# A change to a kernel

A Trainium2 kernel in raw Bass. Each change is traced through the code before it is run; then its result is given, and at the end why.

## The inputs

From the reference program:

~~~python
kernel_name = 'mk_seq_preln_d2_jaxref_r4_5a1958'
~~~

The reference program's inputs, by name, type and shape:

~~~text
L0_attn_x: float32 [2, 2048, 256]
L0_attn_Wq: float32 [256, 256]
L0_attn_Wk: float32 [256, 256]
L0_attn_Wv: float32 [256, 256]
L0_attn_Wa: float32 [256, 512]
L0_attn_Wg: float32 [256, 256]
L0_attn_Wo: float32 [256, 256]
L0_attn_gn_scale: float32 [256]
L0_attn_gn_bias: float32 [256]
L0_attn_ln1_scale: float32 [256]
L0_attn_ln1_bias: float32 [256]
L0_attn_W1: float32 [256, 1024]
L0_attn_b1: float32 [1024]
L0_attn_W2: float32 [1024, 256]
L0_attn_b2: float32 [256]
L0_attn_ln2_scale: float32 [256]
L0_attn_ln2_bias: float32 [256]
L0_ffn_gate_kernel: float32 [256, 64]
L0_ffn_w0: float32 [64, 256, 512]
L0_ffn_w1: float32 [64, 256, 512]
L0_ffn_wo: float32 [64, 512, 256]
L1_attn_norm_weight: float32 [256]
L1_attn_in_proj_w: float32 [1024, 256]
L1_attn_conv_w: float32 [512, 4]
L1_attn_conv_b: float32 [512]
L1_attn_x_proj_w: float32 [48, 512]
L1_attn_dt_proj_w: float32 [512, 16]
L1_attn_dt_proj_b: float32 [512]
L1_attn_A_log: float32 [512, 16]
L1_attn_D: float32 [512]
L1_attn_out_proj_w: float32 [256, 512]
L1_ffn_w_router: float32 [16, 256]
L1_ffn_gate_up_proj: float32 [16, 256, 1024]
L1_ffn_down_proj: float32 [16, 512, 256]
L1_ffn_w_gate: float32 [512, 256]
L1_ffn_w_up: float32 [512, 256]
L1_ffn_w_down: float32 [256, 512]
~~~

## The kernel

This version passes the check below. Parts that the changes do not touch are left out, as marked.

~~~python
import math
from contextlib import ExitStack
import concourse.bass as bass
from concourse import mybir
F32 = mybir.dt.float32
BF16 = mybir.dt.bfloat16
I32 = mybir.dt.int32
U32 = mybir.dt.uint32
ALU = mybir.AluOpType
ACT = mybir.ActivationFunctionType
AX = mybir.AxisListType
P = 128
T = 4096
D = 256
KD = D // P
BATCH = 2
BT = 512
NB = T // BT
SB = NB // BATCH
TPB = BT // P
# ... lines 21 to 23 left out
class Chain:
    def __init__(self, engine, sem, base=0):
        self.engine, self.sem, self.base, self.n = engine, sem, base, 0
    def mark(self, ins):
        self.n += 1
        ins.then_inc(self.sem, 1)
        return self.n
    def wait(self, n):
        self.engine.wait_ge(self.sem, self.base + n)
    def link(self, ins):
        self.wait(self.mark(ins))
def rsqrt(nc, chain, out, v, tmp):
    V = nc.vector
# ... lines 37 to 44 left out
    V = nc.vector
# ... lines 46 to 57 left out
NORM_STEPS = 2 * TPB + 1 + 2 + 3 * 4
class Memory:
    def __init__(self, nc, stack, tag):
        self.nc, self.stack, self.tag, self.sems = nc, stack, tag, []
    def sb(self, name, shape, dt=F32):
        return self.stack.enter_context(self.nc.sbuf_tensor(f"{self.tag}_{name}", shape, dt))
    def ps(self, name, shape, dt=F32):
        return self.stack.enter_context(self.nc.psum_tensor(f"{self.tag}_{name}", shape, dt))
# ... lines 66 to 74 left out
def gate_loop(nc, x_in, w_proj, XN, YS, SG, SUMS, ident, routes):
    TURN = 2.0 * math.pi * (1.0 - 2.0 ** -23)
    AR, AI_, K_, V_, Q_, G_ = range(6)
    SEQ = [(AR, 0), (AI_, 0), (AR, 1), (AI_, 1), (K_, 0), (V_, 0), (K_, 1), (V_, 1), (Q_, 0), (G_, 0), (Q_, 1), (G_, 1)]
    RING = 6
    slot = {fc: n for n, fc in enumerate(SEQ)}
    with ExitStack() as stack:
        m_ = Memory(nc, stack, "gl")
        W = m_.sb("w", [P, KD, 6 * D])
        XNB = m_.sb("xnb", [P, TPB, D])
        XT = m_.sb("xt", [P, KD, BT])
# ... lines 86 to 97 left out
        bank = [m_.ps(f"bank{i}", [P, BT]) for i in range(RING)]
# ... lines 99 to 106 left out
        with nc.Block() as block:
# ... lines 108 to 134 left out
            def _(pe):
# ... lines 136 to 139 left out
                def turn(i):
                    pe.wait_ge(s["xn_done"], i * TPB + TPB)
                    for j in range(TPB):
                        for c in range(KD):
                            mm = pe.transpose(pT[:, c, j * P:(j + 1) * P], XNB[:, j, c * P:(c + 1) * P], ident[:])
                    mm.then_inc(s["xt_raw"], 1)
                def project(i):
                    pe.wait_ge(s["xt_done"], i * KD + KD)
                    for n, (f, c) in enumerate(SEQ):
                        pe.wait_ge(bank_free[n % RING], i * 2 + (n // RING + 1))
                        for k in range(KD):
                            mm = pe.matmul(bank[n % RING][:], W[:, k, f * D + c * P:f * D + (c + 1) * P], XT[:, k],
# ... lines 152 to 159 left out
            def _(act):
                act.wait_ge(s["consts"], 3)
                A_ = nc.scalar.activation
# ... lines 163 to 168 left out
                def body(i, more):
# ... lines 170 to 181 left out
                    for c in range(KD):
                        act.wait_ge(s["m2_done"], i * KD + (c + 1))
                        A_(MAG[:, c], SQR[:, c], ACT.Sqrt).then_inc(s["mag_done"], 1)
# ... lines 185 to 187 left out
                    for c in range(KD):
                        act.wait_ge(s["t_done"], i * KD + (c + 1))
                        A_(PHI[:, c], TAN[:, c], ACT.Arctan).then_inc(s["atan_done"], 1)
                    for c in range(KD):
                        act.wait_ge(proj[Q_], i * KD + (c + 1))
                        A_(QS[:, c], bank_of(Q_, c), ACT.Copy).then_inc(free_of(Q_, c), 1)
                        act.wait_ge(proj[G_], i * KD + (c + 1))
                        A_((SG[:, c, i * BT:(i + 1) * BT] if isinstance(i, int) else SG[:, c, bass.ds(i * BT, BT)]), bank_of(G_, c), ACT.Silu).then_inc(free_of(G_, c), 1)
                    for c in range(KD):
                        act.wait_ge(s["turn_done"], i * KD + (c + 1))
                        A_(ABR[:, c], WR[:, c], ACT.Abs).then_inc(s["abs_done"], 1)
                        A_(SN[:, c], WR[:, c], ACT.Sin, scale=TURN)
                        act.wait_ge(s["abs_done"], i * KD + (c + 1))
                        A_(CS[:, c], ABR[:, c], ACT.Sin, scale=-TURN, bias=quarter[:]).then_inc(s["trig_done"], 1)
# ... lines 202 to 209 left out
            def _(dve):
                V = nc.vector
                pre = Chain(dve, s["pre"])
# ... lines 213 to 235 left out
                PER = 22 * KD
                def body(i, more):
# ... lines 238 to 264 left out
                    for c in range(KD):
# ... lines 266 to 269 left out
                        V.tensor_tensor_scan(UI[:, c], A[:, c], T2[:, c], c_u[:, c, 1:2], ALU.mult, ALU.add)\
                            .then_inc(s["u_done"], 1)
# ... lines 272 to 299 left out
def gate_ffn(nc, g, X, YS, SG, SUMS, ident):
    F = 4 * D
    FC = F // P
    with ExitStack() as stack:
        m_ = Memory(nc, stack, "gf")
# ... lines 305 to 310 left out
        AB = m_.sb("ab", [P, NB, KD, 2])
        Z = m_.sb("z", [P, KD, BT])
        XB = m_.sb("xb", [P, TPB, D])
        R, R2, X1N, X1, O2N = (m_.sb(n, [P, TPB, D]) for n in ("r", "r2", "x1n", "x1", "o2n"))
        XT, H = m_.sb("xt", [P, KD, BT]), m_.sb("h", [P, FC, BT])
# ... lines 316 to 320 left out
        s = {n: m_.sem(n) for n in ("gn_loaded", "wo_loaded", "loaded", "group_done", "st_done", "mean_done", "steps", "z_steps", "z_done", "wo_done",
# ... lines 322 to 325 left out
        with nc.Block() as block:
            @block.sync
            def _(sp):
# ... lines 329 to 333 left out
                for name in rows:
                    sp.dma_start(rows[name][:], g[name].partition_broadcast(P)).then_inc(s["loaded"], 16)
# ... lines 336 to 343 left out
            def _(pool):
# ... lines 345 to 352 left out
                pool.wait_ge(s["loaded"], LOADED)
# ... lines 354 to 377 left out
            def _(pe):
# ... lines 379 to 384 left out
                def wo(i):
                    pe.wait_ge(s["z_done"], i * KD + KD)
                    for j in range(TPB):
                        for k in range(KD):
                            mm = pe.matmul(pO[:, j], Z[:, k, j * P:(j + 1) * P], WO[:, k], start=(k == 0), stop=(k == KD - 1))
                        mm.then_inc(s["wo_done"], 1)
                def turn(i):
                    pe.wait_ge(s["x1_done"], i + 1)
                    for c in range(KD):
                        for j in range(TPB):
                            mm = pe.transpose(pTf[:, c, j * P:(j + 1) * P], X1[:, j, c * P:(c + 1) * P], ident[:])
                    mm.then_inc(s["xt_raw"], 1)
                def ffn(i):
                    pe.wait_ge(s["xt_done"], i * KD + KD)
                    for f in range(FC):
                        pe.wait_ge(s["h_free"], i * FC + (f + 1))
                        for k in range(KD):
                            mm = pe.matmul(pH[f % 2][:], W1[:, k, f * P:(f + 1) * P], XT[:, k], start=(k == 0), stop=(k == KD - 1))
                        mm.then_inc(s["h_ready"], 1)
                    pe.wait_ge(s["h_free"], i * FC + (FC + 2))
                    pe.wait_ge(s["o2n_done"], i * TPB + TPB)
                    for j in range(TPB):
                        for f in range(FC):
                            mm = pe.matmul(pW[:, j], H[:, f, j * P:(j + 1) * P], W2[:, f], start=(f == 0), stop=(f == FC - 1))
                        mm.then_inc(s["w2_done"], 1)
                pe.wait_ge(s["wo_loaded"], 16)
                wo(0)
                pe.wait_ge(s["loaded"], LOADED)
# ... lines 413 to 419 left out
            def _(act):
                act.wait_ge(s["loaded"], LOADED)
                def copy_xt(i):
                    act.wait_ge(s["xt_raw"], i + 1)
                    for c in range(KD):
                        nc.scalar.activation(XT[:, c], pTf[:, c], ACT.Copy).then_inc(s["xt_done"], 1)
# ... lines 426 to 436 left out
            def _(dve):
                V = nc.vector
                pre = Chain(dve, s["steps"])
# ... lines 440 to 451 left out
                pre.link(V.tensor_scalar(VAR[:], VAR[:], 1.0, 1e-6, ALU.mult, ALU.add))
                rsqrt(nc, pre, RS[:], VAR[:], TMP[:])
                gs = gns[:].unsqueeze(1).to_broadcast([P, BATCH, KD])
                gb = gnb[:].unsqueeze(1).to_broadcast([P, BATCH, KD])
                pre.link(V.tensor_tensor(RS[:], RS[:], gs, ALU.mult))
                pre.link(V.tensor_tensor(SQ[:], f_(0), RS[:], ALU.mult))
                pre.link(V.tensor_tensor(SQ[:], gb, SQ[:], ALU.subtract))
                for n, src in ((0, RS), (1, SQ)):
                    pre.link(V.tensor_copy(AB[:, :, :, n].rearrange("p (b s) c -> p b s c", b=BATCH),
                                           src[:].unsqueeze(2).to_broadcast([P, BATCH, SB, KD])))
                def z(i):
                    scale = lambda c, n: AB[:, bass.ds(i, 1), c, n] if not isinstance(i, int) else AB[:, i:i + 1, c, n]
                    for c in range(KD):
                        pre_z = V.tensor_scalar(Z[:, c], YS[:, c, bass.ds(i * BT, BT)], scale(c, 0), scale(c, 1), ALU.mult, ALU.add)
                        pre_z.then_inc(s["z_steps"], 1)
                        dve.wait_ge(s["z_steps"], i * KD + (c + 1))
                        V.tensor_tensor(Z[:, c], Z[:, c], SG[:, c, bass.ds(i * BT, BT)], ALU.mult).then_inc(s["z_done"], 1)
                def norm(i, base, psum, psum_done, residual, buf, out, out_done):
                    ch = Chain(dve, s["steps"], base)
# ... lines 471 to 479 left out
                PER = TPB + NORM_STEPS
# ... lines 481 to 487 left out
                n0 = pre.n
# ... lines 489 to 491 left out
                with dve.Fori(1, NB - 1) as i:
                    dve.wait_ge(s["x1_done"], i)
                    first(i, (i * 2 - 1) * PER + n0)
                    z(i + 1)
                    second(i - 1, (i * 2) * PER + n0)
                dve.wait_ge(s["x1_done"], NB - 1)
                first(NB - 1, (2 * NB - 3) * PER + n0)
                second(NB - 2, (2 * NB - 2) * PER + n0)
                second(NB - 1, (2 * NB - 1) * PER + n0)
        m_.clear()
class Routing:
    def __init__(self, nc, stack, tag, experts, k, width, out=None):
        m_ = Memory(nc, stack, tag)
        self.E, self.K, self.width = experts, k, width
        self.tiles = (T * k + experts * (P - 1)) // P
        self.tiles += -self.tiles % 4
        self.room = T // P
        self.weight = m_.sb("weight", [P, NT, k])
        self.expert = m_.sb("expert", [1, P], I32)
        self.token, self.place = m_.sb("token", [P, P], I32), m_.sb("place", [P, P], I32)
        self.direct = out is not None
        self.lists = nc.dram_tensor(f"{tag}_lists", (experts * self.room + P, 2 * P), I32).ap()
        self.rows = nc.dram_tensor(f"{tag}_rows", (T + P, width), F32).ap()
        self.ys = out if self.direct else nc.dram_tensor(f"{tag}_ys", (T * k, D), F32).ap()
        self.listed = [m_.sem(f"listed{h}") for h in range(2)]
        self.fetched = m_.sem("fetched")
        self.rows_loaded, self.stored = [m_.sem(f"rows_loaded{n}") for n in range(8)], [m_.sem(f"stored{n}") for n in range(4)]
def route(nc, tag, X, gate, r, ident, shared=None):
    E, K = r.E, r.K
    FS = 512 // P
    with ExitStack() as stack:
        m_ = Memory(nc, stack, tag)
        G = m_.sb("gate", [P, KD, E])
        iota_i, iota = m_.sb("iota_i", [P, E], I32), m_.sb("iota", [P, E])
        part_i, part = m_.sb("part_i", [P, 1], I32), m_.sb("part", [P, 1])
        tri, ones = m_.sb("tri", [P, P], BF16), m_.sb("ones", [P, P], BF16)
        onef = m_.sb("onef", [P, E])
        entry = m_.sb("entry", [P, NT, K, 2], I32)
# ... lines 530 to 532 left out
        XN, XT = two("xn", [P, TPB, D]), two("xt", [P, KD, BT])
        SL = two("sl", [P, TPB, K], I32)
        V8, I8 = m_.sb("v8", [P, TPB, 8]), m_.sb("i8", [P, TPB, 8], U32)
        IDX, RK = m_.sb("idx", [P, TPB, K]), m_.sb("rk", [P, TPB, K])
# ... lines 537 to 542 left out
        LIST_I = m_.sb("list_i", [P, 1], I32)
        LST, LF = m_.sb("lst", [P, P, 2], I32), m_.sb("lf", [P, 2, P])
        pT = m_.ps("pT", [P, KD, BT])
        pL, pR = m_.ps("pL", [P, BT]), m_.ps("pR", [P, BT])
        pLt = pL[:, 0:TPB * E].rearrange("p (t e) -> p t e", e=E)
        pRt = pR[:, 0:(TPB + 1) * E].rearrange("p (t e) -> p t e", e=E)
        names = ["loaded", "consts", "pre", "steps", "pool_steps", "xn_done", "xw_done", "xt_raw", "xt_done", "logits_done",
                 "max_done", "index_done", "dif_done", "exp_done", "onehot_done", "rank_done", "slots_ready",
                 "owner_done", "owner_turned", "list_done", "list_turned", "split_done", "x_stored"]
        if shared:
            SW = [m_.sb(f"sw{n}", [P, KD, 512]) for n in range(2)]
            SD = m_.sb("sd", [P, FS, D])
            SIL, IN = m_.sb("sil", [P, 2, BT]), m_.sb("in", [P, FS, BT])
            pG, pU = m_.ps("pG", [P, 2, BT]), m_.ps("pU", [P, 2, BT])
            pS = pT[:].rearrange("p c (t d) -> p (c t) d", d=D)
# ... lines 558 to 562 left out
        def wait(engine, name, value):
            if value > 0:
                engine.wait_ge(s[name], value)
        with nc.Block() as block:
            @block.sync
            def _(sp):
                sp.dma_start(G[:], gate.rearrange("(k p) e -> p k e", p=P)).then_inc(s["loaded"], 16)
                if shared:
                    for dst, src in zip(SW, shared):
                        sp.dma_start(dst[:], src.rearrange("(k p) n -> p k n", p=P)).then_inc(s["loaded"], 16)
                    sp.dma_start(SD[:], shared[2].rearrange("(k p) n -> p k n", p=P)).then_inc(s["loaded"], 16)
                rows = r.rows[0:T].rearrange("(b t p) w -> b p t w", p=P, t=TPB)
                for b in range(NB):
                    sp.wait_ge(s["xw_done" if shared else "xn_done"], (b + 1) * TPB)
                    sp.dma_start(rows[b, :, :, 0:D], XN[b % 2][:]).then_inc(rows_stored[b % 2], 16)
                    if shared:
                        sp.wait_ge(s["shared_added"], b + 2)
                        sp.dma_start(rows[b, :, :, D:2 * D], X[:, b * TPB:(b + 1) * TPB]).then_inc(s["x_stored"], 16)
# ... lines 581 to 613 left out
            def _(pe):
                pe.wait_ge(s["consts"], 1)
                pe.wait_ge(s["loaded"], LOADED)
                if shared:
                    pe.sem_inc(s["shared_added"], 1)
                def turn(b):
# ... lines 620 to 623 left out
                    for c in range(KD):
                        for j in range(TPB):
                            mm = pe.transpose(pT[:, c, j * P:(j + 1) * P], XN[b % 2][:, j, c * P:(c + 1) * P], ident[:])
                    mm.then_inc(s["xt_raw"], 1)
                turn(0)
                for b in range(NB):
# ... lines 630 to 632 left out
                    for j in range(TPB):
                        for k in range(KD):
                            mm = pe.matmul(pLt[:, j], XT[b % 2][:, k, j * P:(j + 1) * P], G[:, k], start=(k == 0), stop=(k == KD - 1))
                    mm.then_inc(s["logits_done"], 1)
# ... lines 637 to 640 left out
                    if shared:
                        for f in range(FS):
                            if f >= 2:
                                pe.wait_ge(s["inner_done"], b * FS + (f - 1))
                            for w, out in zip(SW, (pG, pU)):
                                for k in range(KD):
                                    mm = pe.matmul(out[:, f % 2], w[:, k, f * P:(f + 1) * P], XT[b % 2][:, k], start=(k == 0), stop=(k == KD - 1))
                            mm.then_inc(s["gate_up"], 1)
                    pe.wait_ge(s["onehot_done"], b * TPB + TPB)
                    for j in range(TPB + 1):
                        pe.matmul(pRt[:, j], ident[:], COUNT[:], start=True, stop=False)
                        for q in range(j):
                            mm = pe.matmul(pRt[:, j], ones[:], OH[:, q], start=False, stop=(j == TPB and q == TPB - 1))
                        if j < TPB:
                            mm = pe.matmul(pRt[:, j], tri[:], OH[:, j], start=False, stop=True)
                    mm.then_inc(s["rank_done"], 1)
                    if shared:
# ... lines 658 to 660 left out
                        for j in range(TPB):
                            for f in range(FS):
                                mm = pe.matmul(pS[:, j], IN[:, f, j * P:(j + 1) * P], SD[:, f], start=(f == 0), stop=(f == FS - 1))
                        mm.then_inc(s["shared_done"], 1)
                pe.wait_ge(s["owner_done"], 1)
                pe.matmul(pL[0:1, 0:P], OWNER[:], ident[:], start=True, stop=True).then_inc(s["owner_turned"], 1)
                pe.wait_ge(s["split_done"], 2)
                for w in range(2):
                    mm = pe.transpose(pR[:, w * P:(w + 1) * P], LF[:, w], ident[:])
                mm.then_inc(s["list_turned"], 1)
            @block.scalar
            def _(act):
                def copy_xt(b):
                    act.wait_ge(s["xt_raw"], b + 1)
                    wait(act, "logits_done", b - 1)
                    for c in range(KD):
                        nc.scalar.activation(XT[b % 2][:, c], pT[:, c], ACT.Copy).then_inc(s["xt_done"], 1)
                copy_xt(0)
                for b in range(NB):
                    if b < NB - 1:
                        copy_xt(b + 1)
                    if shared:
                        for f in range(FS):
                            act.wait_ge(s["gate_up"], b * FS + (f + 1))
                            nc.scalar.activation(SIL[:, f % 2], pG[:, f % 2], ACT.Silu).then_inc(s["silu_done"], 1)
                        act.wait_ge(s["dif_done"], b + 1)
                        nc.scalar.activation(EX[:, b * TPB:(b + 1) * TPB], DIF[:, b * TPB:(b + 1) * TPB], ACT.Exp).then_inc(s["exp_done"], 1)
                if not shared:
                    act.wait_ge(s["dif_done"], NB)
                    nc.scalar.activation(EX[:], DIF[:], ACT.Exp).then_inc(s["exp_done"], 1)
            @block.vector
            def _(dve):
                V = nc.vector
                pre = Chain(dve, s["pre"])
# ... lines 695 to 707 left out
                def choose(b):
# ... lines 709 to 724 left out
                    for j in range(TPB):
                        out = OH[:, j] if K == 1 else OH0[:, j]
                        ins = V.tensor_scalar(out, iota[:], IDX[:, j, 0:1], None, ALU.is_equal)
                        if K == 1:
                            ins.then_inc(s["onehot_done"], 1)
# ... lines 730 to 736 left out
                def weigh(b):
                    a, e = b * TPB, (b + 1) * TPB
                    dve.wait_ge(s["exp_done"], b + 1)
# ... lines 740 to 745 left out
                def place(b):
# ... lines 747 to 784 left out
                if not shared:
                    dve.wait_ge(s["exp_done"], 1)
# ... lines 787 to 797 left out
                V.tensor_copy(r.place[:], pR[:, P:2 * P]).then_inc(s["list_done"], 1)
        m_.clear()
def expert_tiles(nc, tag, r, w_all, ident):
    BUF = 4
    FS = 512 // P
    N = r.tiles
    W = r.width
    TURN, AHEAD = 8, 6
    assert N % TURN == 0 and TURN % BUF == 0
    with ExitStack() as stack:
        m_ = Memory(nc, stack, tag)
# ... lines 809 to 812 left out
        WD = [w[:, 2 * KD * 512:].rearrange("p (f n) -> p f n", n=D) for w in WA]
        XR, Y = ring("xr", [P, W], TURN), ring("y", [P, D])
        XT, SIL, IN = ring("xt", [P, KD, P], 2), ring("sil", [P, FS, P], 2), ring("in", [P, FS, P], 2)
# ... lines 816 to 819 left out
        class Tile:
            def __init__(self, q, b):
                self.q, self.b, self.two, self.w = q, b, b % 2, b % BUF
                self.t = q * TURN + b
                self.use = q * (TURN // BUF) + b // BUF
# ... lines 825 to 828 left out
        def steps(engine, body):
# ... lines 830 to 836 left out
        with nc.Block() as block:
# ... lines 838 to 867 left out
            def _(pe):
                def turn(t):
                    pe.wait_ge(x_loaded[t.b], t.q * 16 + 16)
                    for k in range(KD):
                        mm = pe.transpose(pT[t.two][:, k * P:(k + 1) * P], XR[t.b][:, k * P:(k + 1) * P], ident[:])
                    mm.then_inc(s["xt_raw"], 1)
                def up(t):
                    pe.wait_ge(s["xt_done"], t.t + 1)
                    pe.wait_ge(w_loaded[t.w], t.use * 16 + 16)
                    for w, out, done in ((WG, pG, "gate_done"), (WU, pU, "up_done")):
                        for f in range(FS):
                            for k in range(KD):
                                mm = pe.matmul(out[t.two][:, f * P:(f + 1) * P], w[t.w][:, k, f * P:(f + 1) * P],
                                               XT[t.two][:, k], start=(k == 0), stop=(k == KD - 1))
                        mm.then_inc(s[done], 1)
                def down(t):
# ... lines 884 to 886 left out
                    for f in range(FS):
                        mm = pe.matmul(pY[t.two][:, 0:D], IN[t.two][:, f], WD[t.w][:, f], start=(f == 0), stop=(f == FS - 1))
                    mm.then_inc(s["down_done"], 1)
# ... lines 890 to 899 left out
            def _(act):
# ... lines 901 to 904 left out
                def step(t, first, last):
# ... lines 906 to 910 left out
                    nc.scalar.activation(SIL[t.two][:].rearrange("p f t -> p (f t)"), pG[t.two][:], ACT.Silu)\
                        .then_inc(s["silu_done"], 1)
                copy_xt(Tile(0, 0))
                steps(act, step)
            @block.vector
            def _(dve):
                def copy_y(t):
# ... lines 918 to 920 left out
                    if r.direct:
                        nc.vector.tensor_tensor(Y[t.w][:], XR[t.b][:, D:2 * D], pY[t.two][:, 0:D], ALU.add).then_inc(s["y_done"], 1)
                    else:
                        nc.vector.tensor_scalar(Y[t.w][:], pY[t.two][:, 0:D], 1.0, None, ALU.mult).then_inc(s["y_done"], 1)
# ... lines 925 to 933 left out
                steps(dve, step)
                copy_y(Tile(N // TURN - 1, TURN - 1))
        m_.clear()
def state_space(nc, g, X, r, ident):
    DI = 2 * D
    CI = DI // P
    N = 16
    TAPS = 4
    RING = 4
    GROUP = 4
    GROUPS = N // GROUP
    with ExitStack() as stack:
        m_ = Memory(nc, stack, "ss")
        WI, WO = m_.sb("wi", [P, KD, 2 * DI]), m_.sb("wo", [P, CI, D])
        WX, WT = m_.sb("wx", [P, CI, P]), m_.sb("wt", [N, DI])
        norm_w = m_.sb("norm_w", [P, KD])
        conv_w, conv_b, dt_b, skip = m_.sb("conv_w", [P, CI, TAPS]), m_.sb("conv_b", [P, CI]), m_.sb("dt_b", [P, CI]), m_.sb("skip", [P, CI])
        DECAY = m_.sb("decay", [P, CI, N])
        SEL = m_.sb("sel", [P, N], BF16)
        stats, mv = m_.sb("stats", [P, NT, 6]), m_.sb("mv", [P, NT, 2])
        rstd, tmp, var, rms, shift = (m_.sb(n, [P, NT]) for n in ("rstd", "tmp", "var", "rms", "shift"))
# ... lines 955 to 963 stand in the diff
        ROWS, BC2 = m_.sb("rows", [64, BT]), m_.sb("bc2", [P, BT], BF16)
        c_h = m_.sb("c_h", [P, N, CI])
        c_rows = nc.dram_tensor("ss_c_rows", (NB, N, BT), F32).ap()
# ... lines 967 to 974 stand in the diff
        c_loaded = [m_.sem(f"c_loaded{h}") for h in range(2)]
        starts_at = lambda b: b % SB == 0
        bank = lambda b, c: y[:, c] if b == 0 else Q[:]
        def wait(engine, name, value):
            if value > 0:
                engine.wait_ge(s[name], value)
        with nc.Block() as block:
            @block.sync
            def _(sp):
# ... lines 984 to 987 left out
                for dst, src in ((WI, g["in_w"]), (WO, g["out_w"]), (WX, g["xp_w"])):
                    sp.dma_start(dst[:], src.rearrange("(k p) n -> p k n", p=P)).then_inc(s["loaded"], 16)
                sp.dma_start(WT[:], g["dt_w"]).then_inc(s["loaded"], 16)
                for dst, name in ((DECAY, "A_log"), (conv_w, "conv_w")):
                    sp.dma_start(dst[:], g[name].rearrange("(c p) n -> p c n", p=P)).then_inc(s["loaded"], 16)
                for dst, name in ((norm_w, "norm_weight"), (conv_b, "conv_b"), (dt_b, "dt_b"), (skip, "skip")):
                    sp.dma_start(dst[:], g[name].rearrange("(c p) -> p c", p=P), allow_slow_non_contiguous=True)\
                        .then_inc(s["loaded"], 16)
                for b in range(1, NB):
                    fetch(b)
                def store_rows(b):
                    wait(sp, "bc1_done", b + 1)
# ... lines 1000 to 1018 left out
            def _(pool):
                pool.memset(SEL[:], 0.0).then_inc(s["sel_steps"], 1)
                for part in range(1, 4):
                    pool.wait_ge(s["sel_steps"], part)
                    pool.affine_select(out=SEL[:], in_=SEL[:], compare_op=ALU.not_equal, fill=1.0, base=-32 * part,
                                       pattern=[[-1, N]], channel_multiplier=1).then_inc(s["sel_steps"], 1)
                PER = 6
                def low_part(b, half):
# ... lines 1027 to 1029 left out
                    wait(pool, "exp_done", b + 1)
# ... lines 1031 to 1033 left out
                def step_size(b, half):
                    part = slice(2 * half, 2 * half + 2)
                    u, ln, x = DT[b % 2][:, part], LN1[:, part], XC[b % 2][:, part]
# ... lines 1037 to 1040 left out
                def gate(b):
                    wait(pool, "zs_done", b + 1)
                    for c in range(CI):
                        wait(pool, "skip_done", b * CI + (c + 1))
                        pool.tensor_tensor(DTX[b % 2][:, c], DTX[b % 2][:, c], ZS[:, c], ALU.mult).then_inc(s["yz_done"], 1)
                for b in range(NB):
                    prep, tail = b < NB - 1, b > 0
                    for n in range(N):
# ... lines 1049 to 1051 left out
                        if prep and not starts_at(b + 1):
                            pool.tensor_copy(c_h[:, n, :], h[:, :, BT - 1]).then_inc(s["carried"], 1)
                            wait(pool, "carried", (b - b // SB) * N + n + 1)
                        pool.wait_ge(c_loaded[q % 2], 16 * (q // 2 + 1))
                        pool.tensor_tensor(h[:], h[:], CS[q % 2][:, n % GROUP].unsqueeze(1).to_broadcast([P, CI, BT]), ALU.mult)\
# ... lines 1057 to 1059 left out
                        if prep and n in (10, 11):
                            low_part(b + 1, n - 10)
                        if prep and n in (12, 13):
# ... lines 1063 to 1065 left out
            def _(pe):
                pe.wait_ge(s["loaded"], LOADED)
                pe.wait_ge(s["sel_steps"], 4)
                def project(out, w, col, rhs, chunks):
                    for k in range(chunks):
                        mm = pe.matmul(out, w[:, k, col:col + P], rhs[:, k], start=(k == 0), stop=(k == chunks - 1))
                    return mm
                def turn(b, c):
                    if c == 0:
                        wait(pe, "h_done", b * TPB + TPB)
                        wait(pe, "z_done", (b - 1) * CI)
                    else:
                        wait(pe, "ht_done", b * KD + c)
                    for j in range(TPB):
                        mm = pe.transpose(Q[:, j * P:(j + 1) * P], HN[:, j, c * P:(c + 1) * P], ident[:])
                    mm.then_inc(s["t_raw"], 1)
                def x_part(b, c):
# ... lines 1083 to 1090 stand in the diff
                    elif b < NB - 1:
                        wait(pe, "u_done", (b + 2) * CI)
                    else:
# ... lines 1094 to 1100 stand in the diff
                def dt_proj(b, c):
                    if b == 0:
                        wait(pe, "bc1_done", 1)
                    elif c == 0:
                        wait(pe, "bc_done", b + 1)
                    else:
                        wait(pe, "u_done", b * CI + c)
                    pe.matmul(bank(b, c), WT[:, c * P:(c + 1) * P], ROWS[0:N, :], start=True, stop=True).then_inc(s["dt_raw"], 1)
                def spread(b, n):
                    wait(pe, "bc_done", b + 1)
# ... lines 1111 to 1113 left out
                def add_up(b, n):
                    wait(pe, "pr_done", b * N + n + 1)
                    if n == 0 and b == 0:
                        wait(pe, "u_done", CI)
                    elif n == 0:
                        wait(pe, "skip_done", b * CI)
                    for c in range(CI):
                        mm = pe.matmul(y[:, c], ident[:], H[n % RING][:, c], start=(n == 0), stop=(n == N - 1))
                    mm.then_inc(s["summed"], 1)
                def out_part(b, half):
# ... lines 1124 to 1130 stand in the diff
                        wait(pe, "out_done", b * 2 + 1)
                    for j in range(2):
                        t = (half * 2 + j) * P
                        for c in range(CI):
                            mm = pe.matmul(Q[:, j * D:(j + 1) * D], DTX[b % 2][:, c, t:t + P], WO[:, c], start=(c == 0), stop=(c == CI - 1))
                    mm.then_inc(s["out_raw"], 1)
                turn(0, 0)
# ... lines 1138 to 1144 stand in the diff
                spread(0, 0)
                for b in range(NB):
                    prep, tail = b < NB - 1, b > 0
                    for n in range(N):
                        if n < N - 1:
                            spread(b, n + 1)
                        elif prep:
                            spread(b + 1, 0)
                        if prep and n == 0:
                            turn(b + 1, 0)
                        if prep and n in (1, 2, 3, 4):
# ... lines 1156 to 1158 left out
                        if prep and n == 7:
                            x_proj(b + 1)
                        if prep and n in (8, 9):
                            dt_proj(b + 1, 2 * n - 16)
                        if n in (11, 12):
                            z_part(b, 2 * n - 22)
                        if n >= 2:
# ... lines 1166 to 1171 stand in the diff
                            dt_proj(b + 1, 2 * n - 15)
                        if n in (11, 12):
                            z_part(b, 2 * n - 21)
                add_up(NB - 1, N - 2)
                add_up(NB - 1, N - 1)
                out_part(NB - 1, 0)
                out_part(NB - 1, 1)
            @block.scalar
            def _(act):
# ... lines 1181 to 1186 stand in the diff
                    wait(act, "t_raw", b * KD)
                    wait(act, "dt_done", b * 2)
                    for j in range(TPB):
                        t = b * TPB + j
                        A_(HN[:, j], X[:, t], ACT.Identity, scale=rstd[:, t:t + 1], bias=shift[:, t:t + 1]).then_inc(s["h_done"], 1)
                def copy_ht(b, c):
                    wait(act, "t_raw", b * KD + (c + 1))
# ... lines 1194 to 1207 stand in the diff
                    A_(BC[b % 2][:], Q[:], ACT.Copy)
                    A_(ROWS[:], Q[0:64], ACT.Copy).then_inc(s["bc1_done"], 1)
                def copy_dt(b, c):
                    wait(act, "out_raw", b * 2 - 2)
                    wait(act, "dt_raw", b * CI + (c + 1))
                    q = bank(b, c)
                    A_(DTX[b % 2][:, c], q, ACT.Abs, bias=dt_b[:, c:c + 1])
                    A_(DT[b % 2][:, c], q, ACT.Relu, bias=dt_b[:, c:c + 1]).then_inc(s["u_done"], 1)
                def exponential(b):
                    wait(act, "u_done", b * CI + CI)
                    A_(DTX[b % 2][:], DTX[b % 2][:], ACT.Exp, scale=-1.0).then_inc(s["exp_done"], 1)
                def logarithm(b):
                    wait(act, "exp_done", b + 1)
                    wait(act, "dt_done", b * 2)
                    A_(LN1[:], DTX[b % 2][:], ACT.Ln, bias=1.0).then_inc(s["ln_done"], 1)
                def copy_z(b, c):
                    wait(act, "yz_done", b * CI)
                    wait(act, "z_raw", b * CI + (c + 1))
                    A_(ZS[:, c], Q[:], ACT.Copy).then_inc(s["z_done"], 1)
                def silu_z(b):
                    wait(act, "z_done", b * CI + CI)
                    A_(ZS[:], ZS[:], ACT.Silu).then_inc(s["zs_done"], 1)
                def decays(b, n):
                    wait(act, "dt_done", b * 2 + 2)
                    wait(act, "scanned", (b * N + n - 1) * 2)
                    for c in range(CI):
                        ins = A_(DA[n % 2][:, c], DT[b % 2][:, c], ACT.Exp, scale=DECAY[:, c, n:n + 1])
                    ins.then_inc(s["da_done"], 1)
                normalise(0)
                copy_ht(0, 0)
# ... lines 1238 to 1244 stand in the diff
                exponential(0)
                logarithm(0)
                wait(act, "added", (RING + 3) * TPB)
                decays(0, 0)
                for b in range(NB):
                    prep, tail = b < NB - 1, b > 0
                    for n in range(N):
                        if prep and n == 0:
# ... lines 1253 to 1260 stand in the diff
                            wait(act, "added", NB * TPB)
                        if n < N - 1:
                            decays(b, n + 1)
# ... lines 1264 to 1269 stand in the diff
                        if prep and n == 9:
                            exponential(b + 1)
                        if prep and n == 10:
                            logarithm(b + 1)
                        if n in (11, 12):
                            copy_z(b, 2 * n - 22)
                            copy_z(b, 2 * n - 21)
                        if n == 13:
                            silu_z(b)
                        if prep and n == N - 1:
                            decays(b + 1, 0)
            @block.vector
# ... lines 1282 to 1288 stand in the diff
                        t = b * TPB + j
                        V.scalar_tensor_tensor(X[:, t], Y[b][:, j, 0], r.weight[:, t, 0:1], X[:, t], ALU.mult, ALU.add)\
                            .then_inc(s["half_added"], 1)
                    for j in range(TPB):
                        t = b * TPB + j
                        wait(dve, "half_added", t + 1)
                        V.scalar_tensor_tensor(X[:, t], Y[b][:, j, 1], r.weight[:, t, 1:2], X[:, t], ALU.mult, ALU.add)\
                            .then_inc(s["added"], 1)
                def row_stats(first, count):
# ... lines 1298 to 1300 left out
                    norm_stats(nc, pre, lambda j: X[:, a + j], stats[:, a:b], mv[:, a:b], d, t, 1e-5, var=v)
                    pre.link(V.tensor_tensor(v, v, d, ALU.mult))
                    pre.link(V.tensor_tensor(v, v, d, ALU.mult))
                    rsqrt(nc, pre, q, v, t)
                    pre.link(V.tensor_tensor(q, q, v, ALU.mult))
                    pre.link(V.tensor_scalar(q, q, 1e-5, None, ALU.add))
                    pre.link(V.reciprocal(t, q))
                    pre.link(V.tensor_tensor(d, d, t, ALU.mult))
                    V.scalar_tensor_tensor(shift[:, a:b], mv[:, a:b, 0], -1.0, d, ALU.mult, ALU.mult).then_inc(s["stats_ready"], 1)
                def first_steps():
                    ch = Chain(dve, s["tail"])
                    for half in range(2):
                        part = slice(2 * half, 2 * half + 2)
                        e, u = DTX[0][:, part], DT[0][:, part]
                        wait(dve, "exp_done", 1)
                        ch.link(V.tensor_scalar(REST, e, 1.0, 1.0, ALU.add, ALU.subtract))
                        ch.link(V.tensor_tensor(REST, e, REST, ALU.subtract))
                        ch.link(V.tensor_tensor(u, u, REST, ALU.add))
                    for half in range(2):
                        part = slice(2 * half, 2 * half + 2)
                        u = DT[0][:, part]
                        wait(dve, "ln_done", 1)
# ... lines 1323 to 1341 stand in the diff
                    ch.link(V.tensor_scalar(BC2[:], Q[:], 1.0, None, ALU.mult))
                    V.tensor_scalar(bc[2 * 32:3 * 32], Q[2 * 32:3 * 32], 1.0, None, ALU.mult)
                    V.tensor_tensor(bc[3 * 32:], Q[3 * 32:], BC2[3 * 32:], ALU.subtract).then_inc(s["bc_done"], 1)
                def add_skip(b):
                    wait(dve, "summed", b * N + N)
                    for c in range(CI):
                        V.scalar_tensor_tensor(DTX[b % 2][:, c], XC[b % 2][:, c], skip[:, c:c + 1], y[:, c], ALU.mult, ALU.add)\
                            .then_inc(s["skip_done"], 1)
                def add_out(b, half):
                    wait(dve, "out_raw", b * 2 + (half + 1))
                    x = X[:, b * TPB + 2 * half:b * TPB + 2 * half + 2]
                    V.tensor_tensor(x, x, Q[:].rearrange("p (t d) -> p t d", d=D), ALU.add).then_inc(s["out_done"], 1)
                def half_step(b, n, half):
# ... lines 1355 to 1359 left out
                    V.tensor_tensor(DBU[:], DTX[b % 2][:, part], bB[:].unsqueeze(1).to_broadcast([P, 2, BT]), ALU.mult)\
# ... lines 1361 to 1364 left out
                    for c in (2 * half, 2 * half + 1):
                        first = 0.0 if starts_at(b) else c_h[:, n, c:c + 1]
                        ins = V.tensor_tensor_scan(H[n % RING][:, c], DA[n % 2][:, c], DBU[:, c % 2], first, ALU.mult, ALU.add)
                    ins.then_inc(s["scanned"], 1)
                add_experts(0)
                row_stats(0, 1)
                dve.wait_ge(s["loaded"], LOADED)
                dve.wait_ge(s["decay_done"], 1)
# ... lines 1373 to 1382 stand in the diff
                for b in range(NB):
                    prep, tail = b < NB - 1, b > 0
                    for n in range(N):
# ... lines 1386 to 1393 stand in the diff
                            split_bc(b + 1)
                        half_step(b, n, 1)
                add_skip(NB - 1)
                add_out(NB - 1, 0)
                add_out(NB - 1, 1)
        m_.clear()
def build(nc, g, out):
    with ExitStack() as stack:
        m_ = Memory(nc, stack, "all")
        ident = m_.sb("ident", [P, P])
        X = m_.sb("x", [P, NT, D])
        r0, r1 = Routing(nc, stack, "moe0", 64, 2, D), Routing(nc, stack, "moe1", 16, 1, 2 * D, out)
        with ExitStack() as inner:
            m_ = Memory(nc, inner, "attn")
            YS, SG = m_.sb("ys", [P, KD, T]), m_.sb("sg", [P, KD, T])
            SUMS = m_.sb("sums", [P, NB * KD * 4])
            gate_loop(nc, g["x"], g["w_proj"], X, YS, SG, SUMS, ident, (r0, r1))
            gate_ffn(nc, g, X, YS, SG, SUMS, ident)
        route(nc, "route0", X, g["router0"], r0, ident)
        expert_tiles(nc, "experts0", r0, g["w_all0"], ident)
        state_space(nc, g, X, r0, ident)
        route(nc, "route1", X, g["router1"], r1, ident, shared=(g["sh_gate"], g["sh_up"], g["sh_down"]))
        expert_tiles(nc, "experts1", r1, g["w_all1"], ident)
def mamba_layout(inputs):
# ... lines 1418 to 1420 left out
    return {"in_w": L("in_proj_w").T, "out_w": L("out_proj_w").T, "dt_w": L("dt_proj_w").T,
            "xp_w": np.concatenate([w[:16], w[:16], w[16:], w[16:], w[16:]]).T,
            "A_log": L("A_log"), "conv_w": L("conv_w"), "norm_weight": L("norm_weight"), "conv_b": L("conv_b"),
            "dt_b": L("dt_proj_b"), "skip": L("D")}
# ... lines 1425 to 1428 left out
def layout(inputs):
# ... lines 1430 to 1433 left out
    g["x"] = A("x").reshape(T, D)
# ... lines 1435 to 1446 left out
_OUTS = [((BATCH, T // BATCH, D), "float32")]
# ... lines 1448 to 1462 left out
~~~

## The check

Each version is built for the chip and then run in the instruction-level simulator with its race detector on. The run must end, and the outputs must be finite and agree with the reference within bounds. A version can fail by a data race, a semaphore race, a deadlock, NaN or inf, wrong values, a read of memory that it has not written, or a refusal by the build. The simulator fills memory that was never written with NaN and refuses most reads of bytes that still belong to an earlier tile.

## Change 1, to the kernel above

~~~diff
--- before.py
+++ after.py
@@ -955,9 +955,10 @@
         HN = m_.sb("hn", [P, TPB, D])
         REST = HN[:].rearrange("p (a t) d -> p a (t d)", a=2)
         XR = m_.sb("xr", [P, CI, TAPS - 1 + BT])
+        TAP = m_.sb("tap", [P, CI, TAPS, P])
         two = lambda name, shape, dt=F32: [m_.sb(f"{name}{b}", shape, dt) for b in range(2)]
         HT, XC, DT, DTX, BC = two("ht", [P, KD, BT]), two("xc", [P, CI, BT]), two("dt", [P, CI, BT]), two("dtx", [P, CI, BT]), two("bc", [P, BT], BF16)
-        ZS, LN1 = m_.sb("zs", [P, CI, BT]), m_.sb("ln1", [P, CI, BT])
+        ZS, LN1 = m_.sb("zs", [P, CI, BT]), XR[:, :, TAPS - 1:]
         DA, CS = two("da", [P, CI, BT]), two("cs", [P, GROUP, BT])
         H = [m_.sb(f"h{b}", [P, CI, BT]) for b in range(RING)]
         Y = [b[:].rearrange("p a t -> p (a t)").rearrange("p (j k d) -> p j k d", k=r.K, d=D) for b in H + CS + DA]
@@ -967,8 +968,8 @@
         y, DBU, bB = m_.ps("y", [P, CI, BT]), m_.ps("dbu", [P, 2, BT]), m_.ps("bB", [P, BT])
         Q = m_.ps("q", [P, BT])
         s = {n: m_.sem(n) for n in (
-            "loaded", "sel_steps", "decay_done", "pre", "stats_ready", "steps", "h_done", "t_raw", "ht_done", "x_raw", "x_done",
-            "z_raw", "z_done", "conv_done", "xc_done", "zs_done", "xp_raw", "bc1_done", "bc_done", "dt_raw", "u_done", "exp_done",
+            "loaded", "sel_steps", "decay_done", "pre", "stats_ready", "steps", "h_done", "t_raw", "ht_done", "x_raw",
+            "z_raw", "z_done", "taps_done", "conv_raw", "xc_done", "zs_done", "xp_raw", "bc1_done", "bc_done", "dt_raw", "u_done", "exp_done",
             "ln_done", "tail", "dt_done", "dtx_done", "spread", "da_done", "dbu_done", "scanned", "pr_done", "summed", "c_stored",
             "skip_done", "yz_done", "out_raw", "out_done", "half_added", "added", "carried", "xr_done")}
         fetched = [m_.sem(f"fetched{b}") for b in range(NB)]
@@ -1083,8 +1084,13 @@
                     if c == 0:
                         wait(pe, "ht_done", b * KD + KD)
                     elif b > 0:
-                        wait(pe, "conv_done", b * CI + c)
+                        wait(pe, "xc_done", b * CI + c)
                     project(bank(b, c), WI, c * P, HT[b % 2], KD).then_inc(s["x_raw"], 1)
+                def convolve(b, c):
+                    wait(pe, "xr_done", b * CI + (c + 1))
+                    for t in range(TAPS):
+                        mm = pe.matmul(bank(b, c), TAP[:, c, t], XR[:, c, t:t + BT], start=(t == 0), stop=(t == TAPS - 1))
+                    mm.then_inc(s["conv_raw"], 1)
                 def z_part(b, c):
                     if c > 0:
                         wait(pe, "z_done", b * CI + c)
@@ -1094,7 +1100,7 @@
                         wait(pe, "out_done", b * 2)
                     project(Q[:], WI, DI + c * P, HT[b % 2], KD).then_inc(s["z_raw"], 1)
                 def x_proj(b):
-                    wait(pe, "xc_done", b + 1)
+                    wait(pe, "xc_done", b * CI + CI)
                     if b > 1:
                         wait(pe, "out_done", (b - 1) * 2)
                     project(Q[:], WX, 0, XC[b % 2], CI).then_inc(s["xp_raw"], 1)
@@ -1124,7 +1130,7 @@
                     if half == 0:
                         wait(pe, "yz_done", b * CI + CI)
                         if b < NB - 2:
-                            wait(pe, "conv_done", (b + 3) * CI)
+                            wait(pe, "xc_done", (b + 3) * CI)
                         else:
                             wait(pe, "z_done", (b + 1) * CI)
                     else:
@@ -1138,7 +1144,9 @@
                 turn(0, 1)
                 for c in range(CI):
                     x_part(0, c)
-                wait(pe, "conv_done", CI)
+                wait(pe, "taps_done", 1)
+                for c in range(CI):
+                    convolve(0, c)
                 x_proj(0)
                 for c in range(CI):
                     dt_proj(0, c)
@@ -1166,6 +1174,8 @@
                             add_up(b, n - 2)
                         elif tail:
                             add_up(b - 1, n + N - 2)
+                        if prep and n in (1, 2, 3, 4):
+                            convolve(b + 1, n - 1)
                         if prep and n == 0:
                             turn(b + 1, 1)
                         if prep and n in (8, 9):
@@ -1181,6 +1191,10 @@
                 A_ = nc.scalar.activation
                 act.wait_ge(s["loaded"], LOADED)
                 A_(DECAY[:], DECAY[:], ACT.Exp).then_inc(s["decay_done"], 1)
+                for c in range(CI):
+                    for t in range(TAPS):
+                        tap = A_(TAP[:, c, t], ident[:], ACT.Copy, scale=conv_w[:, c, t:t + 1])
+                tap.then_inc(s["taps_done"], 1)
                 act.wait_ge(s["decay_done"], 2)
                 def normalise(b):
                     act.wait_ge(s["stats_ready"], 1 if b == 0 else 2)
@@ -1194,14 +1208,11 @@
                     A_(HT[b % 2][:, c], Q[:], ACT.Copy, scale=norm_w[:, c:c + 1]).then_inc(s["ht_done"], 1)
                 def copy_x(b, c):
                     wait(act, "x_raw", b * CI + (c + 1))
-                    q = bank(b, c)
-                    A_(XR[:, c, TAPS - 1:], q, ACT.Copy).then_inc(s["xr_done"], 1)
-                    wait(act, "xr_done", b * CI + (c + 1))
-                    A_(q, q, ACT.Identity, scale=conv_w[:, c, TAPS - 1:], bias=conv_b[:, c:c + 1]).then_inc(s["x_done"], 1)
-                def silu_x(b):
-                    wait(act, "conv_done", b * CI + CI)
-                    A_(XC[b % 2][:], XC[b % 2][:], ACT.Silu).then_inc(s["xc_done"], 1)
-                    A_(XR[:, :, 0:TAPS - 1], XR[:, :, BT:], ACT.Copy, scale=0.0 if starts_at(b + 1) else 1.0)
+                    A_(XR[:, c, TAPS - 1:], bank(b, c), ACT.Copy).then_inc(s["xr_done"], 1)
+                def silu_x(b, c):
+                    wait(act, "conv_raw", b * CI + (c + 1))
+                    A_(XC[b % 2][:, c], bank(b, c), ACT.Silu, bias=conv_b[:, c:c + 1]).then_inc(s["xc_done"], 1)
+                    A_(XR[:, c, 0:TAPS - 1], XR[:, c, BT:], ACT.Copy, scale=0.0 if starts_at(b + 1) else 1.0)
                 def copy_bc(b):
                     wait(act, "xp_raw", b + 1)
                     wait(act, "c_stored", 16 * b)
@@ -1238,7 +1249,8 @@
                 copy_ht(0, 1)
                 for c in range(CI):
                     copy_x(0, c)
-                silu_x(0)
+                for c in range(CI):
+                    silu_x(0, c)
                 copy_bc(0)
                 for c in range(CI):
                     copy_dt(0, c)
@@ -1253,8 +1265,6 @@
                             normalise(b + 1)
                         if prep and n in (2, 3, 4, 5):
                             copy_x(b + 1, n - 2)
-                        if prep and n == 6:
-                            silu_x(b + 1)
                         if prep and n == 8:
                             copy_bc(b + 1)
                         if b == 0 and n == 0:
@@ -1264,6 +1274,8 @@
                         if prep and n == 0:
                             copy_ht(b + 1, 0)
                             copy_ht(b + 1, 1)
+                        if prep and n in (2, 3, 4, 5):
+                            silu_x(b + 1, n - 2)
                         if prep and n in (8, 9):
                             copy_dt(b + 1, 2 * n - 16)
                             copy_dt(b + 1, 2 * n - 15)
@@ -1282,7 +1294,7 @@
             def _(dve):
                 V = nc.vector
                 pre = Chain(dve, s["pre"])
-                pre.link(V.memset(XR[:], 0.0))
+                pre.link(V.memset(XR[:, :, 0:TAPS - 1], 0.0))
                 def add_experts(b):
                     dve.wait_ge(fetched[b], 16)
                     for j in range(TPB):
@@ -1323,19 +1335,9 @@
                         V.tensor_tensor(u, u, LN1[:, part], ALU.add).then_inc(s["dt_done"], 1)
                         wait(dve, "dt_done", half + 1)
                         V.tensor_tensor(DTX[0][:, part], u, XC[0][:, part], ALU.mult).then_inc(s["dtx_done"], 1)
-                PER = CI * (TAPS - 2) + 2
-                def convolve(b, c):
-                    ch = Chain(dve, s["steps"], b * PER + c * (TAPS - 2))
-                    wait(dve, "x_done", b * CI + (c + 1))
-                    for t in range(TPB - 1):
-                        q = bank(b, c)
-                        out = q if t < TAPS - 2 else XC[b % 2][:, c]
-                        ins = V.scalar_tensor_tensor(out, XR[:, c, t:t + BT], conv_w[:, c, t:t + 1], q, ALU.mult, ALU.add)
-                        if t < TAPS - 2:
-                            ch.link(ins)
-                    ins.then_inc(s["conv_done"], 1)
+                PER = 2
                 def split_bc(b):
-                    ch = Chain(dve, s["steps"], b * PER + CI * (TAPS - 2))
+                    ch = Chain(dve, s["steps"], b * PER)
                     wait(dve, "bc1_done", b + 1)
                     bc = BC[b % 2]
                     ch.link(V.tensor_tensor(Q[:], Q[:], bc[:], ALU.subtract))
@@ -1373,10 +1375,8 @@
                 V.tensor_scalar(DECAY[:], DECAY[:], -1.0, None, ALU.mult).then_inc(s["decay_done"], 1)
                 add_experts(1)
                 add_experts(2)
-                for c in range(CI):
-                    convolve(0, c)
-                    add_experts(c + 3)
-                add_experts(NB - 1)
+                for b in range(3, NB):
+                    add_experts(b)
                 split_bc(0)
                 row_stats(1, NB - 1)
                 first_steps()
@@ -1386,8 +1386,6 @@
                         half_step(b, n, 0)
                         if tail and n == 2:
                             add_skip(b - 1)
-                        if prep and n in (2, 3, 4, 5):
-                            convolve(b + 1, n - 2)
                         if tail and n in (6, 7):
                             add_out(b - 1, n - 6)
                         if prep and n == 8:
~~~

### Trace

**Step 1. The hunks in order.**
- Allocation: adds `TAP` [P,4,4,128]. `LN1` becomes the view `XR[:, :, 3:]`.
- Semaphores: `x_done` and `conv_done` go; `taps_done` and `conv_raw` come.
- PE `x_part`: for b>0, c>0 it waits `xc_done` b*4+c. New `convolve(b, c)` does four matmuls TAP × XR into `bank(b, c)`.
- PE `x_proj` waits `xc_done` b*4+4. `out_part` half 0 waits `xc_done` (b+3)*4.
- PE prologue: waits `taps_done`, then `convolve(0, c)`. Loop: `convolve(b + 1, n - 1)` at n=1..4, after `add_up`.
- ACT: builds `TAP`. `copy_x` only fills XR. `silu_x(b, c)` is per chunk, PSUM to `XC`, plus a halo copy. It is called at n=2..5 after `decays`.
- DVE: memset covers only the halo, `convolve` is gone, `PER = 2`, and `add_experts` 3..7 run straight.

**Step 2. Space and operands.** `TAP` takes 4·4·128·4 = 8192 bytes per partition, and the old `LN1` took 4·512·4 = 8192, so the sum is level. PSUM stays at y 4 + dbu 2 + bB 1 + Q 1 = 8 banks. The view starts 12 bytes into a row, which is aligned for fp32. Each convolve matmul is [128×128] by [128×512] into one bank.

**Step 3. Arithmetic.** `TAP[:, c, t]` is `ident` scaled per partition by `conv_w[:, c, t:t+1]`, a diagonal. Since lhsT.T @ rhs is formed, row m gets w[m]·XR[m, t:t+512], summed over t=0..3. Tap 3 meets columns 3..514, the current samples, as the old `conv_w[:, c, TAPS - 1:]` did. Bias now enters inside Silu, which gives the same function. The group has start at t=0 and stop at t=3, and its bank holds no other open group.

**Step 4. Who writes XR before block 0 reads it?** Columns 0..2 come from the DVE memset, whose `pre.link` is waited before `row_stats(0, 1)`. ACT `normalise(0)` waits `stats_ready`, and `xr_done` follows through `h_done`, `t_raw`, `ht_done` and `x_raw`. Columns 3..514 come from `copy_x(0, c)`. `convolve(0, c)` waits `xr_done` c+1, and `taps_done` covers TAP. All bytes are written and ordered.

**Step 5. Can the LN1 alias destroy live XR data?** For block b+1, ACT saves the halo from columns 512..514 in `silu_x(b + 1, c)`, n=2..5, after `conv_raw`. `logarithm(b + 1)` writes the view only at n=10. Its readers increment `dt_done`, as the printed `V.tensor_tensor(u, u, LN1[:, part], ALU.add)` does for block 0. `decays(b + 1, 0)` waits `dt_done` (b+1)*2+2 before any `copy_x(b + 2, ...)`. Pool's own read sits in left-out lines of `step_size`. The printed waits keep the alias apart.

**Step 6. Q through x chunks, block b=1, preparing 2.** PE n=1: `x_part(2,0)` writes Q. ACT n=2: `copy_x(2,0)` reads it and makes `xr_done` 9. PE `convolve(2,0)` waits 8+1=9 and rewrites Q, making `conv_raw` 9. ACT `silu_x(2,0)` reads Q and makes `xc_done` 9. PE n=2: `x_part(2,1)` waits `xc_done` 2*4+1=9. The last chunk gives `xc_done` 12, which `x_proj(2)` and `out_part(0, 0)` (3*4=12) wait for. Q has one user at a time. In block 0 each chunk owns a bank of `y`, and `dt_proj(0, c)` follows `xc_done` 4.

**Step 7. Does PE blocking on ACT close a cycle?** At PE n=1, `convolve(b+1,0)` needs ACT to reach n=2. That takes `decays(b, 2)`, waiting `scanned` (16b+1)*2, the scans of n=0, for which every spread has been issued. At PE n=4, `convolve(b+1,3)` needs ACT n=5, past `decays(b, 5)`, so scans through n=3. H[3] was released by `add_up(b-1, 15)` at PE n=1. No cycle appears.

**Step 8. Step counts.** `split_bc` has two links, so base b*2 and `PER = 2` agree: block 0 ends at 2, block 1 starts from 2. The Y buffers in H, CS and DA still stand behind `added` 28 and 32 on ACT.

**Step 9. Who still reads XC when ACT now writes it?** The writer of `XC[b % 2][:, c]` moved from DVE, where the last tap wrote it, to ACT's `silu_x`. Another reader is DVE `add_skip(b - 1)`, which reads `XC[(b - 1) % 2][:, c]`. Blocks b-1 and b+1 share parity, so the buffer is the same. On DVE, n=2 runs `half_step(b, 2, 0)`, then `add_skip(b - 1)`. The removed `convolve(b + 1, 0)` came after it on that same queue. Does a wait now replace this order?

Take b=1, n=2. `silu_x(2, 0)` writes XC[0][:, 0]; `add_skip(0)` reads XC[0][:, 0]. The ancestors of the ACT write are:
- `conv_raw` 9, from PE `convolve(2, 0)` at PE n=1. Before it PE did `spread(1, 2)`, `x_part(2, 0)` and `add_up(0, 15)`. These wait on `bc_done`, `ht_done`, `pr_done`, `xr_done` and bB being free. None can wait for DVE n=2, because `half_step(1, 2, 0)` itself needs `spread(1, 2)`.
- ACT `decays(1, 3)` before it: `scanned` (16+2)*2 = 36, meaning DVE scans through n=1 only.

`add_skip(0)` stands after `half_step(1, 2, 0)`, whose increment would be scanned 37. PE's `skip_done` wait is in `add_up(1, 0)` at n=2, after `convolve(2, 0)`. Nothing before `silu_x(2, 0)` waits `skip_done`. Conversely, `add_skip(0)` waits only `summed` 16, which does not order it before or after the ACT write. Read and write on two engines are therefore unordered.

**Step 10. Extent.** Chunks 1..3 are safe: `convolve(2, 1)` follows `add_up(1, 0)`, which waits `skip_done` 4. Chunk 0 is exposed for every b from 1 to 6. The Trainium skill's architecture page says engines run independent streams ordered only by semaphores, so program position on ACT and DVE gives nothing here. If the write won, the skip term would use block b+1's values, finite but wrong; the race is met regardless of who wins.

**Step 11. Weighing.** Space, arithmetic, the LN1 alias, Q use and progress all hold on the printed lines. The missing order between `silu_x(b + 1, 0)` and `add_skip(b - 1)` on `XC` chunk 0 is present on every schedule. The forecast is that the race detector reports it in `state_space`, at b=1.

Verdict before the run: it fails with a data race (chance of passing: 4 in 100).

### Result

The version failed with a data race.

~~~text
RaceCondition: Single-core race (core 0)
WRITE(ss_xc0) without proper synchronization with prior op READ(ss_xc0) which is DVE instruction #2114, but this WRITE is only synchronized with DVE instructions through #2110.
Prior Instruction I-10556 : DVE TensorScalarPtr wait:S[ss_summed]>=16 out=[dt.float32@ss_dtx0_set:[[2048, 128], [1, 512]]] in=[dt.float32@ss_xc0_set:[[2048, 128], [1, 512]], dt.float32@ss_skip_set:[[4, 128], [1, 1]], dt.float32@ss_y_set:[[2048, 128], [1, 512]]] op0=AluOpType.mult reverse0=False op1=AluOpType.add reverse1=False apply_transpose=False is_tensor_scalar_addr=False is_scalar_tensor_tensor=True is_tensor_tensor_scan=False negate_second_output=False  update:S[ss_skip_done]++1
Current Instruction I-8800 : ACT Activation wait:S[ss_conv_raw]>=9 out=[dt.float32@ss_xc0_set:[[2048, 128], [1, 512]]] in=[dt.float32@ss_q_set:[[512, 128], [1, 512]], dt.float32@ss_conv_b_set:[[4, 128], [1, 1]], 1, 0] func=ActivationFunctionType.Silu  update:S[ss_xc_done]++1
  Fi
~~~

## Trying a fix

Step 9 found this fault. ACT I-8800 is `silu_x(2, 0)` writing ss_xc0 at conv_raw 9; DVE #2114 is `add_skip(0)`, reading it after summed 16, while ACT is synchronized only through #2110. The message is cut after `Fi`. `silu_x` has to wait for the same chunk's `skip_done`.

~~~diff
--- before.py
+++ after.py
@@ -1212,4 +1212,5 @@
                 def silu_x(b, c):
                     wait(act, "conv_raw", b * CI + (c + 1))
+                    wait(act, "skip_done", (b - 2) * CI + (c + 1))
                     A_(XC[b % 2][:, c], bank(b, c), ACT.Silu, bias=conv_b[:, c:c + 1]).then_inc(s["xc_done"], 1)
                     A_(XR[:, c, 0:TAPS - 1], XR[:, c, BT:], ACT.Copy, scale=0.0 if starts_at(b + 1) else 1.0)
~~~

For block 2, chunk 0 the wait is for 1, made by `add_skip(0)`; blocks 0 and 1 give values of at most 0, so no wait. The new risk is a cycle, but `add_skip(0)` needs `half_step(1, 2, 0)`, whose `decays(1, 2)` ACT issued earlier, and `summed` 16, from `add_up(0, 15)` before `convolve(2, 0)` on PE. What remains is a hidden fault around the `LN1` alias in the left-out Pool lines, which seems unlikely. Chance of passing: 87 in 100.

The patched version passed the check.

The pass confirms that the reported race is gone and that the left-out Pool lines hid no second fault in the simulator; the patched version was not run on a chip. The patch cures the fault: chunk 0 of `silu_x` gains the missing order. For chunks 1 to 3 the wait adds none, since `add_up(b, 0)` already supplied it. It gives up only the freedom of that first `silu_x`, its halo copy included, to run before `add_skip`.

## Why change 1 failed

The Trainium skill's architecture page gives the rule: engines run in parallel and only semaphores order them. In the passing kernel DVE itself wrote `XC` through `convolve(b + 1, 0)`, queued after `add_skip(b - 1)` and behind the `ch.link` waits of its first two taps, and ACT's in-place Silu waited `conv_done`. A chip could be harmed: an early Silu gives the skip term block 2's values (not run).

The trace in hindsight. Step 9 decided it, and its bound of 36 fits the message. Step 10's limit to chunk 0 also recounts: b=1 to 6 is where both `prep` and `tail` hold. One reason in Step 9 is too weak: that `half_step(1, 2, 0)` needs `spread(1, 2)` rules out only a wait in or before that spread, while `x_part(2, 0)`, `add_up(0, 15)` and `convolve(2, 0)` are queued after it and are cleared only by their own waits. Step 5 rested partly on the left-out lines of `step_size`, as it said. Step 8 says more than the print shows about `CS`: the ACT waits for `added` 28 and 32 stand before the first writes of the two `DA` buffers, while what the filling of `CS` waits for is left out. Step 9's "Nothing before `silu_x(2, 0)` waits `skip_done`" also leaned on left-out lines, such as the `x_part` call in PE's loop; the race report settles it. The patched version keeps the `LN1` view, `TAP` and the new convolution, which supports steps 2 to 8 in the simulator.

To carry over. When the writer of a double-buffered tile moves to another engine, list every reader of the block two back and find what orders each before the new write, which for a reader on another engine must be a semaphore, directly or through a chain of waits; the old writer's own waits on the reader's engine may have been the only protection.
